# A change to a kernel

A Trainium2 kernel in raw Bass. Each change is traced through the code before it is run; then its result is given, and at the end why.

## The kernel

This version passes the check below. Parts that the changes do not touch are left out, as marked.

~~~python
from contextlib import ExitStack
import numpy as np
import concourse.bass as bass
from concourse import mybir
F32 = mybir.dt.float32
BF16 = mybir.dt.bfloat16
I32 = mybir.dt.int32
U32 = mybir.dt.uint32
ALU = mybir.AluOpType
ACT = mybir.ActivationFunctionType
AX = mybir.AxisListType
P = 128
NB, SEQ, D = 4, 1024, 128
TT = SEQ // P
# ... lines 15 to 34 left out
CH = NB * P
# ... lines 36 to 100 left out
def build(nc, a, out):
    ctx = ExitStack()
    with ctx:
# ... lines 104 to 108 left out
        idf = sb("idf", [P, P])
# ... lines 110 to 121 left out
        class Norm:
            def __init__(self, name, slots=1, since=0):
                s = lambda n: ctx.enter_context(nc.semaphore(f"{name}_{n}"))
# ... lines 125 to 199 left out
        with ExitStack() as sc:
# ... lines 201 to 244 left out
            xtr = sb("xtr", [P, CH], F32, sc)
            flat = xtr[:, 0:4 * 4 * 3 * HG].rearrange("p (a n) -> p a n", a=4)
            warmed = xtr[:, CH - 1:CH]
# ... lines 248 to 308 left out
            xns0 = [xn[:], Psum[:, 1, 0, 0:CH].rearrange("p (b d) -> p b d", b=NB)]
# ... lines 310 to 313 left out
            def _(sp):
# ... lines 315 to 326 left out
                sp.dma_start(idf[:], a["c_idf"]).then_inc(ld_f, 16)
# ... lines 328 to 369 left out
            def _(pe):
# ... lines 371 to 404 left out
                def norms_turned(n, c, alone):
# ... lines 406 to 408 left out
                    for u in range(4):
                        last = nc.tensor.transpose(W[BANK[k]][:, u * P:(u + 1) * P], rows_n[:, u * P:(u + 1) * P], idf[:])
# ... lines 411 to 444 left out
                def route_rows(n):
# ... lines 446 to 448 left out
                    for u in range(NB):
                        last = nc.tensor.transpose(W[BANK["XR"]][:, u * P:(u + 1) * P], X[:, first_tile + u, b, :], idf[:])
# ... lines 451 to 553 left out
                def masses_turned(t, p, ahead):
# ... lines 555 to 562 left out
                    for u in range(4):
                        last = nc.tensor.transpose(W[1][:, u * P:(u + 1) * P], rows_d[:, u * P:(u + 1) * P], idf[:])
# ... lines 565 to 615 left out
                def turned(h):
# ... lines 617 to 619 left out
                    for b in range(NB):
                        last = nc.tensor.transpose(S[h % 2][:, b * P:(b + 1) * P], xns0[h % 2][:, b, :], idf[:])
# ... lines 622 to 625 left out
                for s in range(STEPS + 1):
                    prepare(0, 0, 0, f"{s}a", True)
                    prepare(0, 0, 0, f"{s}b", True)
                    if s == 2:
# ... lines 630 to 632 left out
                        nc.tensor.transpose(O[:, 0:H * NNULL], nk2[:].rearrange("p a d -> p (a d)"), idf[0:H * NNULL, 0:H * NNULL]).then_inc(null_t, 1)
# ... lines 634 to 652 left out
            def _(act):
# ... lines 654 to 741 left out
                def settled(h):
# ... lines 743 to 750 left out
                    nc.scalar.activation(to, S[h % 2][:, 0:CH].rearrange("p (b n) -> p b n", b=NB), ACT.Copy,
# ... lines 752 to 778 left out
            def _(dve):
# ... lines 780 to 919 left out
                    dve.wait_ge(x_sum, PAST_SUM + 4 * NG * (b + 1))
                    if m:
                        dve.wait_ge(early.done, m)
                    hold(dve)
                    early.vector_stats(dve, X[:, first_tile:first_tile + NB, b], m)
                def route_apply(t):
                    m, b, first_tile = HALF_AT[t]
                    early.vector_apply(dve, X[:, first_tile:first_tile + NB, b], X[:, first_tile:first_tile + NB, b], m)
                def route_pick(n):
                    m = HALF_AT[n - 1][0]
                    dve.wait_ge(prep_mm, prepared(n, "XL"))
                    if m:
                        dve.wait_ge(rq_ok, m)
                    hold(dve)
                    rows = lambda x: x.rearrange("p (b e) -> p b e", e=E0)
                    first_of(dve, rows(W[BANK["XL"]][:, 0:NB * E0]), rtop[:, 0], req[:], rkey[:], rtop[:, 1], rhot[:], rpick, m,
                             rows(rank[:, 0:NB * E0]), E0)
                    dve.sem_inc(prep_ev[BANK["XL"]], 1)
                def route_place(n):
                    m, b, first_tile = HALF_AT[n - 1]
                    wide = NB * E0
                    dve.wait_ge(prep_mm, prepared(n, "XK"))
                    dve.wait_ge(rh_ok, m + 1)
                    hold(dve)
                    nc.vector.tensor_tensor(rspot[:, 0], W[BANK["XK"]][:, 0:wide].rearrange("p (b e) -> p b e", e=E0),
                                            held[:].unsqueeze(1).broadcast_to([P, NB, E0]), ALU.add).then_inc(rp_ok, 1)
                    dve.wait_ge(rp_ok, m + 1)
                    hold(dve)
                    nc.vector.tensor_tensor(held[:], held[:], W[BANK["XK"]][:, wide:wide + E0], ALU.add).then_inc(rh_ok, 1)
                    nc.vector.tensor_tensor(rspot[:, 1], rspot[:, 0], rhot[:], ALU.mult).then_inc(rq_ok, 1)
                    dve.wait_ge(rh_ok, m + 2)
                    dve.sem_inc(prep_ev[BANK["XK"]], 1)
                    dve.wait_ge(rq_ok, m + 1)
                    with nc.allow_low_precision("row numbers"):
                        nc.vector.tensor_reduce(place[:, first_tile:first_tile + NB, b], rspot[:, 1], AX.X, ALU.add).then_inc(rd_ok, 1)
                def masses_out(t, p):
                    dve.wait_ge(out_mm, formed(t, p, 0))
                    hold(dve)
                    nc.vector.tensor_copy(rows_d[:], W[0][:]).then_inc(out_ev[0], 1)
                def shares_out(t, p):
                    dve.wait_ge(out_mm, formed(t, p, 1))
                    hold(dve)
                    nc.vector.reciprocal(rden[:, p], W[1][:].rearrange("p (u j x) -> p u j x", u=4, j=4)[:, :, :, 0]).then_inc(out_ev[1], 1)
                def outputs_out(t, p, half_):
                    for hh in range(2):
                        dve.wait_ge(out_mm, formed(t, p, 2 + 2 * half_ + hh))
                        if hh == 0:
                            dve.wait_ge(out_ev[1], stored(t, p, 1, 1))
                            dve.wait_ge(x_sum, PAST_SUM + 4 * t + 2 * p + half_ - 1)
                        hold(dve)
                        nc.vector.tensor_tensor(part[:, half_, hh], W[hh][:].rearrange("p (u d) -> p u d", u=4),
                                                rden[:, p, :, 2 * half_ + hh].unsqueeze(2).broadcast_to([P, 4, D]),
                                                ALU.mult).then_inc(out_ev[hh], 1)
                def gather(t, p, half_):
                    b = t // NG
                    dve.wait_ge(out_ev[0], stored(t, p, 0, half_ + 2))
                    dve.wait_ge(out_ev[1], stored(t, p, 1, half_ + 2))
                    hold(dve)
                    nc.vector.tensor_tensor(part[:, half_, 0], part[:, half_, 0], part[:, half_, 1], ALU.add).then_inc(summed, 1)
                    dve.wait_ge(summed, 4 * t + 2 * p + half_ + 1)
                    hold(dve)
                    x = X[:, 4 * half_:4 * half_ + 4, bass.ds(b, 1), :].rearrange("p u a d -> p (u a) d")
                    nc.vector.tensor_tensor(x, x, part[:, half_, 0], ALU.add).then_inc(x_sum, 1)
                def turn(t, r, ahead):
                    past = not isinstance(t, int) or t
                    for s in range(STEPS):
                        if s == 0 and past:
                            prepare(t, r, "18a")
                            add(t - 1, 1, NKT - 1)
                            gather(t - 1, 0, 0)
                            gather(t - 1, 0, 1)
                        if s in (5, 6) and past:
                            gather(t - 1, 1, s - 5)
                        if s == 1 and past:
                            masses_out(t - 1, 1)
                        if s in (3, 4) and past:
                            outputs_out(t - 1, 1, s - 3)
                        if s == 10:
                            masses_out(t, 0)
                        if s in (12, 13):
# ... lines 1000 to 1006 stand in the diff
                            shares_out(t - 1, 1)
                        if s == 11:
                            shares_out(t, 0)
                        if ahead:
                            prepare(t + 1, 1 - r, f"{s}b")
                        for k in late.get(s, ()):
                            add(t, k // NKT, k % NKT)
                        if t in HALF_AT and s == 2:
                            route_stats(t)
                        if t in HALF_AT and s == 5:
                            route_apply(t)
                def finish(t):
                    add(t, 1, NKT - 1)
                    gather(t, 0, 0)
                    gather(t, 0, 1)
                    masses_out(t, 1)
                    shares_out(t, 1)
                    for half_ in range(2):
                        outputs_out(t, 1, half_)
                        gather(t, 1, half_)
                nc.vector.memset(zero[:], 0.0).then_inc(zero_ok, 1)
                nc.vector.memset(half[:, 0, :], -0.5)
                nc.vector.memset(half[:, 1, :], 0.5).then_inc(consts, 1)
                nc.vector.memset(ones[:], 1.0)
                nc.vector.memset(xT[:, :, 0:NNULL], 0.0).then_inc(consts, 1)
                dve.wait_ge(ld_x[0], 16)
                for h in range(2):
                    first.vector_stats(dve, half_of(h), h)
                for h in range(2):
                    first.vector_apply(dve, half_of(h), xns0[h], h)
                dve.wait_ge(ld_c, LDC)
                dve.wait_ge(ld_w, LDW)
                nc.vector.scalar_tensor_tensor(scl[:, 2:3], scl[:, 0:1], ATT_SCALE, scl[:, 1:2], ALU.mult, ALU.mult).then_inc(scale_ok, 1)
                dve.wait_ge(scale_ok, 1)
                nc.vector.tensor_scalar(sums[:, 0, 2:4], sums[:, 0, 0:2], scl[:, 2:3], scl[:, 2:3], ALU.mult, ALU.mult).then_inc(consts, 1)
                nc.vector.tensor_scalar(lim[:, 0:1], scl[:, 2:3], -1.0, None, ALU.mult).then_inc(lim_ok, 1)
                dve.wait_ge(lim_ok, 1)
                nc.vector.tensor_tensor(lim[:, 1:2], lim[:, 0:1], scl[:, 2:3], ALU.max).then_inc(lim_ok, 1)
                nc.vector.memset(rows_n[:, 0:P], 1.0)
                dve.wait_ge(lim_ok, 2)
                dve.wait_ge(ld_f, 32)
                nc.vector.tensor_scalar(rows_n[:, P:2 * P], idf[:], lim[:, 1:2], None, ALU.mult).then_inc(lim_ok, 1)
                nc.vector.tensor_tensor(nks[:, 1, :], nks[:, 0, :], nks[:, 0, :], ALU.mult).then_inc(null_ss, 1)
                dve.wait_ge(null_ss, 1)
                nc.vector.tensor_reduce(nkss[:, 0:1], nks[:, 1, :], AX.X, ALU.add).then_inc(null_ss, 1)
                dve.wait_ge(null_ss, 2)
                nc.vector.tensor_scalar(nkss[:, 0:1], nkss[:, 0:1], 1e-24, None, ALU.max).then_inc(null_ss, 1)
                dve.wait_ge(null_rn, 1)
                nc.vector.tensor_scalar(nk2[:], nks[:, 0, :].unsqueeze(1).broadcast_to([H * NNULL, 2, DH]), nkss[:, 1:2], None,
                                        ALU.mult).then_inc(null_k, 1)
                dve.wait_ge(ld_r, 32)
                nc.vector.tensor_copy(held[:], eoff).then_inc(rh_ok, 1)
                for h in range(2, TT):
                    if h % 2 == 0:
                        dve.wait_ge(ld_x[h // 2], 16)
                    first.vector_stats(dve, half_of(h), h)
                dve.wait_ge(g_mm, 1)
                nc.vector.tensor_tensor(w1m[:], S[0][:, 0:D], blk[:], ALU.mult).then_inc(g_ok, 1)
                dve.wait_ge(m_mm, 1)
                nc.vector.tensor_reduce(lim[:, 2:3], S[1][:, 512:512 + P], AX.X, ALU.max).then_inc(lim_ok, 1)
                nc.vector.tensor_copy(w1q[:, 1, :], S[1][:, 0:D]).then_inc(m_ok, 1)
                dve.wait_ge(lim_ok, 4)
                keys = tabs[:, FLAT[0]:, 0:KEYS]
                nc.vector.tensor_scalar(keys, keys, lim[:, 2:3], None, ALU.subtract).then_inc(lim_ok, 1)
                for s in range(STEPS + 1):
                    prepare(0, 0, f"{s}a")
                    prepare(0, 0, f"{s}b")
                    for h in DVE_LAPS.get(s, ()):
                        dve.wait_ge(xnt_mm, h - 1)
                        hold(dve)
                        first.vector_apply(dve, half_of(h), xns0[h % 2], h)
                turn(0, 0, True)
                for i in range(TURNS // 2 - 1):
                    turn(2 * i + 1, 1, True)
                    turn(2 * i + 2, 0, True)
                turn(TURNS - 1, 1, False)
                finish(TURNS - 1)
            @block.gpsimd
            def _(pool):
                def tables(n, r):
# ... lines 1087 to 1158 left out
        gu0 = sb("gu0", [P, E0, 2 * I0])
        dw0 = sb("dw0", [P, E0, NK0, D])
        gw1 = sb("gw1", [P, NE1 * I1])
# ... lines 1162 to 1171 left out
        with ExitStack() as sc:
# ... lines 1173 to 1180 left out
            xts = sb("xts0", [P, 2, CH], F32, sc)
# ... lines 1182 to 1201 left out
            B = [ps(f"B{i}", [P, 512], F32, sc) for i in range(8)]
            T, R0, RK, TOT = B[0:2], B[2:4], B[4:6], B[6:8]
            G, U, XP, HP, YP = B[0:2], B[2:4], B[4], B[5:7], B[7]
# ... lines 1205 to 1216 left out
                for i in range((NBLK - 8) // 4):
                    for r in range(4):
                        step(4 * i + (r + 6), (r + 2) % 4, lambda d: i + (r + 6 + d) // 4)
                for s in range(NBLK - 2, NBLK + 1):
                    step(s, s % 4, lambda d: (s + d) // 4)
            def real(j):
                return not isinstance(j, int) or 0 <= j < NBLK
            def since(engine, sem, n, scale=1):
                if not isinstance(n, int) or n > 0:
                    engine.wait_ge(sem, scale * n)
            @block.sync
            def _(sp):
                sp.dma_start(gu0[:], a["gu0"]).then_inc(ld_g, 16)
                sp.dma_start(dw0[:], a["dw0"]).then_inc(ld_g, 16)
                sp.dma_start(rw1[:], a["rw1"]).then_inc(ld_3, 16)
                sp.dma_start(gb1[:], a["gb1"].partition_broadcast(P)).then_inc(ld_3, 16)
                sp.dma_start(ob1[:], a["ob1"].partition_broadcast(P)).then_inc(ld_3, 16)
                for dst, src in ((gw1, "gw1"), (uw1, "uw1"), (dw1, "dw1"), (sel1, "c_sel1")):
                    sp.dma_start(dst[:], a[src].bitcast(dst.dtype)).then_inc(ld_3, 16)
                sp.wait_ge(cnt, 9)
                sp.wait_ge(put, 16 * TT * NB)
                sp.wait_ge(st_zy, 16 * TURNS)
                def rows(t, j):
                    at = sp.value_load(r_of[0:1, bass.ds(j, 1)], min_val=0, max_val=(E0 * FULL + GAP) // P - 1)
                    return t.rearrange("(k p) d -> p k d", p=P)[:, bass.ds(at, 1), :].rearrange("p k d -> p (k d)")
                def load(j, ph):
                    since(sp, x_mm, j - 3)
                    sp.dma_start(xb[:, ph, :], rows(xg, j)).then_inc(ld_xb[ph], 16)
                def store(j, ph):
                    sp.wait_ge(y_ev, j + 1)
                    sp.dma_start(rows(yg, j), yb[:, ph, :]).then_inc(st_y[ph], 16)
                for j in range(8):
                    load(j, j % 4)
                    if j >= 6:
                        store(j - 6, (j - 6) % 4)
                for i in range((NBLK - 8) // 4):
                    for r in range(4):
                        load(4 * i + (r + 8), r)
                        store(4 * i + (r + 2), (r + 2) % 4)
                for j in range(NBLK - 6, NBLK):
                    store(j, j % 4)
            @block.tensor
            def _(pe):
                def turned(c):
                    pe.wait_ge(norms[c % 2].done, nr(c) + 1)
                    if c >= 2:
                        pe.wait_ge(t_ok, c - 1)
                    for b in range(NB):
                        last = nc.tensor.transpose(T[c % 2][:, b * P:(b + 1) * P], X[:, NB * c + b, NB - 1, :], idf[:])
                    last.then_inc(t_mm, 1)
                def logits(c):
                    pe.wait_ge(t_ok, c + 1)
                    if c >= 2:
                        pe.wait_ge(pick, 5 * c - 8)
                    for b in range(NB):
                        last = nc.tensor.matmul(R0[c % 2][:, b * E0:(b + 1) * E0], xts[:, c % 2, b * P:(b + 1) * P], rw0[:],
                                                start=True, stop=True)
                    last.then_inc(r0_mm, 1)
                def ranks(c):
                    pe.wait_ge(pick, 5 * c + 5)
                    if c >= 2:
                        pe.wait_ge(rk_ok, c - 1)
                        pe.wait_ge(hold_ok, c - 1)
                    hot = hot0[:, c % 2].rearrange("p b e -> p (b e)")
                    nc.tensor.matmul(RK[c % 2][:, 0:NB * E0], tri[:, 0, :], hot, start=True, stop=False)
                    for b in range(1, NB):
                        nc.tensor.matmul(RK[c % 2][:, b * E0:NB * E0], tri[:, 1, :], hot[:, 0:(NB - b) * E0],
                                         start=False, stop=b == NB - 1)
                    for b in range(NB):
                        last = nc.tensor.matmul(TOT[c % 2][:, 0:E0], tri[:, 1, :], hot[:, b * E0:(b + 1) * E0],
                                                start=b == 0, stop=b == NB - 1)
                    last.then_inc(rk_mm, 1)
                for c in range(RG + 2):
                    if c < RG:
                        turned(c)
                    if 1 <= c <= RG:
                        logits(c - 1)
                    if c >= 2:
                        ranks(c - 2)
                pe.wait_ge(ld_g, 32)
# ... lines 1297 to 1302 stand in the diff
                    nc.tensor.transpose(XP[:, 0:P], xb[:, ph, :], idf[:]).then_inc(x_mm, 1)
                def expert(j):
                    return pe.value_load(e_of[0:1, bass.ds(j, 1)], min_val=0, max_val=E0 - 1)
                def gate_up(j, ph):
                    e = expert(j)
                    pe.wait_ge(x_ev, j + 1)
                    since(pe, hid_ok, j - 1)
                    w = gu0[:, bass.ds(e, 1), :].rearrange("p a n -> p (a n)")
                    nc.tensor.matmul(G[ph % 2][:, 0:I0], xbt[:, ph % 2, :], w[:, 0:I0], start=True, stop=True).then_inc(g_mm2, 1)
                    nc.tensor.matmul(U[ph % 2][:, 0:I0], xbt[:, ph % 2, :], w[:, I0:], start=True, stop=True).then_inc(u_mm, 1)
                def turn_hid(j, ph):
                    pe.wait_ge(hid_ok, j + 1)
                    since(pe, h_ev, j - 1)
                    for k, (at, n) in enumerate(KB0):
                        last = nc.tensor.transpose(HP[ph % 2][0:n, k * P:(k + 1) * P], hid[:, ph % 2, at:at + n], idf[:])
                    last.then_inc(h_mm, 1)
                def down(j, ph):
                    e = expert(j)
                    pe.wait_ge(h_ev, j + 1)
                    since(pe, y_ev, j)
                    for k, (at, n) in enumerate(KB0):
                        last = nc.tensor.matmul(YP[:, 0:D], hts[0:n, ph % 2, k, :],
                                                dw0[0:n, bass.ds(e, 1), k, :].rearrange("p a d -> p (a d)"),
                                                start=k == 0, stop=k == NK0 - 1)
                    last.then_inc(dn, 1)
                def step(s, ph, lap):
                    if real(s + 1):
                        gate_up(s + 1, (ph + 1) % 4)
                    if real(s + 2):
                        turn(s + 2, (ph + 2) % 4, lap(2))
                    if real(s):
                        turn_hid(s, ph)
                    if real(s - 1):
                        down(s - 1, (ph + 3) % 4)
                steady(pe, step)
            @block.scalar
            def _(act):
                for c in range(RG):
                    act.wait_ge(t_mm, c + 1)
                    if c >= 2:
                        act.wait_ge(r0_mm, c - 1)
                    nc.scalar.copy(xts[:, c % 2, :], T[c % 2][:]).then_inc(t_ok, 1)
                def step(s, ph, lap):
                    if real(s + 1):
                        j, k = s + 1, (ph + 1) % 2
                        act.wait_ge(g_mm2, j + 1)
                        since(act, hid_ok, j - 1)
                        nc.scalar.activation(sg[:, k, :], G[k][:, 0:I0], ACT.Silu).then_inc(sil, 1)
                    if real(s + 2):
                        j, k = s + 2, ph % 2
                        act.wait_ge(x_mm, j + 1)
                        since(act, u_mm, j - 1)
                        nc.scalar.copy(xbt[:, k, :], XP[:, 0:P]).then_inc(x_ev, 1)
                    if real(s):
                        act.wait_ge(h_mm, s + 1)
                        since(act, dn, s - 1)
                        nc.scalar.copy(hts[:, ph % 2].rearrange("p k n -> p (k n)"), HP[ph % 2][:, 0:NK0 * P]).then_inc(h_ev, 1)
                steady(act, step)
            @block.vector
            def _(dve):
                def pick_of(c):
                    if c >= 2:
                        dve.wait_ge(rk_mm, c - 1)
                    dve.wait_ge(r0_mm, c + 1)
                    first_of(dve, R0[c % 2][:, 0:NB * E0].rearrange("p (b e) -> p b e", b=NB), top0[:, 0, :], eq0[:], key0[:],
                             top0[:, 1, :], hot0[:, c % 2], pick, c, rank[:, 0:NB * E0].rearrange("p (b e) -> p b e", b=NB), E0)
                def place_of(c):
                    dve.wait_ge(rk_mm, c + 1)
                    if c:
                        dve.wait_ge(hold_ok, c)
                    nc.vector.tensor_tensor(spot[:, 0], RK[c % 2][:, 0:NB * E0].rearrange("p (b e) -> p b e", b=NB),
                                            held[:].unsqueeze(1).broadcast_to([P, NB, E0]), ALU.add).then_inc(rk_ok, 1)
                    dve.wait_ge(rk_ok, c + 1)
                    nc.vector.tensor_tensor(spot[:, 1], spot[:, 0], hot0[:, c % 2], ALU.mult).then_inc(spot_ok, 1)
                    nc.vector.tensor_tensor(held[:], held[:], TOT[c % 2][:, 0:E0], ALU.add).then_inc(hold_ok, 1)
                    dve.wait_ge(spot_ok, c + 1)
                    with nc.allow_low_precision("row numbers"):
                        nc.vector.tensor_reduce(place[:, NB * c:NB * c + NB, NB - 1], spot[:, 1], AX.X, ALU.add).then_inc(dst_ok, 1)
                def group(c):
                    return X[:, NB * c:NB * c + NB, NB - 1, :]
# ... lines 1383 to 1414 left out
                for k in range(2):
                    nc.vector.memset(HP[k][KB0[-1][1]:P, (NK0 - 1) * P:NK0 * P], 0.0)
                def step(s, ph, lap):
                    if real(s + 1):
# ... lines 1419 to 1422 left out
                        nc.vector.tensor_tensor(hid[:, k, :], sg[:, k, :], U[k][:, 0:I0], ALU.mult).then_inc(hid_ok, 1)
# ... lines 1424 to 1430 left out
            def _(pool):
# ... lines 1432 to 1439 left out
        with ExitStack() as sc:
# ... lines 1441 to 1445 left out
            XT = sb("XT", [P, 2, CH], F32, sc)
            comb1 = sb("comb1", [3 * NE1, 2, CH], BF16, sc)
            xts = sb("xts", [P, CH], F32, sc)
            sg = sb("sg", [P, 2, CH], F32, sc)
            hid = sb("hid", [P, 3, CH], F32, sc)
            ys = sb("ys", [P, CH], F32, sc)
# ... lines 1452 to 1460 left out
            ots1 = sb("ots1", [P, CH], F32, sc)
# ... lines 1462 to 1472 left out
            raw = sb("raw", [P, 2, CH], F32, sc)
            xs = sb("xs", [P, NB, D], F32, sc)
            G = [ps(f"G3{i}", [P, CH], F32, sc) for i in range(2)]
            U = [ps(f"U3{i}", [P, CH], F32, sc) for i in range(2)]
            M = ps("M3", [P, CH], F32, sc)
            Y = ps("Y3", [P, CH], F32, sc)
            W = ps("W3", [P, 2, CH], F32, sc)
# ... lines 1480 to 1483 left out
            C = W[0:3 * NE1, 0, 0:CH // 2].bitcast(BF16)
# ... lines 1485 to 1499 left out
            LAG, LEAD = 2, 3
            KS = NJ1 * TT
# ... lines 1502 to 1514 left out
            def _(sp):
# ... lines 1516 to 1520 left out
            def _(pe):
                def rows_turned(c):
# ... lines 1523 to 1525 left out
                    for b in range(NB):
                        last = nc.tensor.transpose(T[:, b, :], x2[:, b, :], idf[:])
# ... lines 1528 to 1530 left out
                    wait_some(pe, yb_ok, c)
                    for b in range(NB):
                        last = nc.tensor.matmul(QV[:, b, :], xts[:, b * P:(b + 1) * P],
                                                w1q[:].rearrange("p a d -> p (a d)"), start=True, stop=True)
                    last.then_inc(qv_mm, 1)
                def sums_turned(c):
                    pe.wait_ge(o1_ok, 2 * c + 2)
                    pe.wait_ge(qv_ok, c + 1)
                    wait_some(pe, x3_ok, c)
                    wait_some(pe, c_ok, c)
                    for b in range(NB):
                        last = nc.tensor.transpose(T[:, b, :], o1[:, b, :], idf[:])
                    last.then_inc(o_mm, 1)
                def form(c):
                    pe.wait_ge(ots_ok, c + 1)
                    pe.wait_ge(qv_ok, c + 1)
                    wait_some(pe, lg_ok, c)
                    wait_some(pe, x5_ok, c - 1)
                    for b in range(NB):
                        last = nc.tensor.matmul(Y1[:, b, :], ots1[:, b * P:(b + 1) * P], ow1[:], start=True, stop=True)
                    last.then_inc(y_mm, 1)
                def normed_turned(c):
                    pe.wait_ge(norm2.done, c + 1)
                    pe.wait_ge(qv_ok, min(c + 2, TT))
                    wait_some(pe, c_ok, c)
                    pe.wait_ge(ots_ok, c + 1)
                    for b in range(NB):
                        last = nc.tensor.transpose(T[:, b, :], X[:, c, b, :], idf[:])
                    last.then_inc(x3_mm, 1)
                def route(c):
                    pe.wait_ge(x3_ok, c + 1)
                    pe.wait_ge(yb_ok, c + 1)
                    pe.wait_ge(qv_ok, min(c + 2, TT))
                    wait_some(pe, x5_ok, c - 1)
                    for b in range(NB):
                        last = nc.tensor.matmul(R[:, b, :], XT[:, c % 2, b * P:(b + 1) * P], rw1[:], start=True, stop=True)
                    last.then_inc(r_mm, 1)
                def combine(c):
                    pe.wait_ge(w3_ok, 3 * c + 3)
                    pe.wait_ge(x3_ok, c + 1)
                    pe.wait_ge(ots_ok, c + 1)
                    pe.wait_ge(x2_ok, min(c + 2, TT))
                    for b in range(NB):
                        last = nc.tensor.transpose(C[:, b * P:(b + 1) * P],
                                                   w3[:, b, :, :].rearrange("p a e -> p (a e)"), idb[:])
                    last.then_inc(c_mm, 1)
                def gate_up(c, j):
                    n, k = ROWS[j], NJ1 * c + j
                    if j == 0:
                        pe.wait_ge(x3_ok, c + 1)
                    wait_some(pe, prod_ok, k - 1)
                    for w, o in ((gw1, G), (uw1, U)):
                        last = nc.tensor.matmul(o[k % 2][0:n, :], w[:, j * P:j * P + n], XT[:, c % 2, :], start=True, stop=True)
                    last.then_inc(gu5, 1)
                def share(c, j):
                    k = NJ1 * c + j
                    if j == 0:
                        pe.wait_ge(c_ok, c + 1)
                    wait_some(pe, hid5_ok, k)
                    nc.tensor.matmul(M[:], sel1[:, j, :], comb1[:, c % 2, :], start=True, stop=True).then_inc(m5, 1)
                def down(k):
                    c, j = k // NJ1, k % NJ1
                    if j == 0:
                        wait_some(pe, ys5_ok, c)
                    pe.wait_ge(hid5_ok, k + 1)
                    nc.tensor.matmul(Y[:], dw1[0:ROWS[j], j, :], hid[0:ROWS[j], k % 3, :], start=j == 0,
                                     stop=j == NJ1 - 1).then_inc(dn5, 1)
                def last_turned(c):
                    pe.wait_ge(ys5_ok, c + 1)
                    pe.wait_ge(qv_ok, min(c + 3, TT))
                    pe.wait_ge(yb_ok, min(c + 2, TT))
                    pe.wait_ge(lg_ok, min(c + 2, TT))
                    wait_some(pe, x5_ok, c)
                    for b in range(NB):
                        last = nc.tensor.transpose(T5[:, b, :], ys[:, b * P:(b + 1) * P], idf[:])
                    last.then_inc(y5_t, 1)
                def slot(u, j):
                    n, i = net_slot(u, j)
                    k = NJ1 * n + i
                    if live(n):
                        gate_up(n, i)
                    if j == 0 and live(u - 1):
                        form(u - 1)
                    if i == 0 and live(n):
                        combine(n)
                    if 0 <= k - LAG < KS:
                        down(k - LAG)
                    if j == 0 and live(u):
                        rows_turned(u)
                    if live(n):
# ... lines 1621 to 1626 stand in the diff
                        normed_turned(u - 1)
                    if j == 3 and live(u - 1):
# ... lines 1629 to 1635 stand in the diff
                def rows_normed(c):
                    wait_some(act, yb_pre, c)
                    wait_some(act, x2_mm, c)
                    norm.scalar_apply(act, X[:, c], x2, n2(c))
                def rows_home(c):
                    act.wait_ge(x2_mm, c + 1)
                    wait_some(act, qv_mm, c)
                    nc.scalar.copy(xts[:].rearrange(TOK, b=NB), T).then_inc(x2_ok, 1)
                def queries_values(c):
                    act.wait_ge(qv_mm, c + 1)
                    wait_some(act, pr_ok, 2 * c)
                    wait_some(act, dif_ok, c)
                    nc.scalar.copy(qv[:].rearrange("p a b d -> p b a d"),
                                   QV.rearrange("p b (a d) -> p b a d", a=2)).then_inc(qv_ok, 1)
                def squares(c):
                    act.wait_ge(dif_ok, c + 1)
                    wait_some(act, dist_ok, c)
                    nc.scalar.activation(sqd[:], dif[:], ACT.Square).then_inc(sqd_ok, 1)
                def exponentials(c):
                    act.wait_ge(dist_ok, c + 1)
                    act.wait_ge(init, 3)
                    wait_some(act, wn_ok, c)
                    at = 0
                    for t in range(NB - 1):
                        n = NB - 1 - t
                        w = dist[:, at:at + n, :]
                        nc.scalar.activation(wf[:, t, t + 1:NB, :], w, ACT.Exp, scale=-(DH1 ** -0.5))
                        last = nc.scalar.activation(wf[:, t + 1:NB, t, :], w, ACT.Exp, scale=-(DH1 ** -0.5))
                        at += n
                    last.then_inc(wf_ok, 1)
                def sums_home(c):
                    act.wait_ge(o_mm, c + 1)
                    wait_some(act, y_mm, c)
                    nc.scalar.copy(ots1[:].rearrange(TOK, b=NB), T).then_inc(ots_ok, 1)
                def normed_home(c):
                    act.wait_ge(x3_mm, c + 1)
                    if c >= 2:
                        act.wait_ge(gu5, NJ1 * (c - 1))
                        act.wait_ge(r_mm, c - 1)
                    nc.scalar.copy(XT[:, c % 2, :].rearrange(TOK, b=NB), T).then_inc(x3_ok, 1)
                def sigmoids(c):
                    act.wait_ge(lg_ok, c + 1)
                    wait_some(act, ex1_ok, c)
                    nc.scalar.activation(sc1[:, 1], sc1[:, 0], ACT.Exp, scale=-1.0).then_inc(ex_ok, 1)
                def shares_home(c):
                    act.wait_ge(c_mm, c + 1)
                    if c >= 2:
                        act.wait_ge(m5, NJ1 * (c - 1))
                    nc.scalar.copy(comb1[:, c % 2, :], C).then_inc(c_ok, 1)
                def silu(c, j):
                    n, k = ROWS[j], NJ1 * c + j
                    act.wait_ge(gu5, k + 1)
                    wait_some(act, prod_ok, k - 1)
                    nc.scalar.activation(sg[0:n, k % 2, :], G[k % 2][0:n, :], ACT.Silu).then_inc(silu5, 1)
                def net_home(c):
                    act.wait_ge(dn5, NJ1 * c + NJ1)
                    wait_some(act, y5_t, c)
                    nc.scalar.copy(ys[:], Y[:]).then_inc(ys5_ok, 1)
                def slot(u, j):
                    if j == 0 and live(u):
                        rows_normed(u)
                    n, i = net_slot(u, j)
                    if j == 8 and live(u - 2):
                        net_home(u - 2)
                    if j == 2 and live(u):
                        queries_values(u)
                    if j == 3 and live(u):
                        squares(u)
                    if j == 1 and live(u - 3):
                        norm1.scalar_apply(act, xs, X[:, u - 3], n4(u - 3))
                    if live(n):
                        silu(n, i)
                    if i == 0 and live(n):
                        shares_home(n)
                    if j == 0 and live(u):
                        rows_home(u)
                    if j == 1 and live(u - 1):
                        norm2.scalar_apply(act, y2, X[:, u - 1], u - 1)
                    if j == 2 and live(u - 1):
                        normed_home(u - 1)
# ... lines 1716 to 1723 left out
            def _(dve):
# ... lines 1725 to 1818 left out
                def gated(c, j):
                    n, k = ROWS[j], NJ1 * c + j
                    dve.wait_ge(silu5, k + 1)
                    nc.vector.tensor_tensor(raw[0:n, k % 2, :], sg[0:n, k % 2, :], U[k % 2][0:n, :],
                                            ALU.mult).then_inc(prod_ok, 1)
                def shared(c, j):
# ... lines 1825 to 1828 left out
                    nc.vector.tensor_tensor(hid[0:n, k % 3, :], raw[0:n, k % 2, :], M[0:n, :],
# ... lines 1830 to 1875 left out
            def _(pool):
# ... lines 1877 to 1903 left out
    engine.nop(nofuse=True)
def layout(x):
# ... lines 1906 to 1909 left out
    down = x["L0_ffn_down_w"].transpose(0, 2, 1)
    dw0 = np.zeros((P, E0 * NK0, D), np.float32)
    for e in range(E0):
        for k, (at, rows) in enumerate(KB0):
            dw0[:rows, e * NK0 + k] = down[e, at:at + rows]
    both = lambda ew, sw: np.concatenate([ew, sw[None]], axis=0)
# ... lines 1916 to 1923 left out
    return {
# ... lines 1925 to 1932 left out
        "gu0": f(np.concatenate([x["L0_ffn_gate_w"], x["L0_ffn_up_w"]], axis=1).transpose(2, 0, 1)),
# ... lines 1934 to 1937 left out
        "gw1": f(gate), "uw1": f(up), "dw1": dw1,
# ... lines 1939 to 1954 left out
~~~

## The check

Each version is built for the chip and then run in the instruction-level simulator with its race detector on. The run must end, and the outputs must be finite and agree with the reference within bounds. A version can fail by a data race, a semaphore race, a deadlock, NaN or inf, wrong values, a read of memory that it has not written, or a refusal by the build. The simulator fills memory that was never written with NaN and refuses most reads of bytes that still belong to an earlier tile. The race detector takes semaphore waits and drains, with what follows from them, as order. Queue order serves between TensorE's matmuls and transposes, except in the row-tile case below; on another engine it does not order a compute instruction's write after an earlier compute instruction's read, whatever the distance. It also counts as data races, when nothing orders them, two engines on one PSUM bank and 32-partition quadrant, reads included; two matmuls from different row tiles of one tiling mode into one bank and quadrant; and two Pool instructions in which different Q7 cores both read or both write the same 16 partitions, the cores being counted from each operand's start partition. A wait on an engine's compute instruction covers its earlier compute instructions. Most reads of SBUF or PSUM bytes last written under another tensor's name are refused, padding included.

## Change 1, to the kernel above

~~~diff
--- before.py
+++ after.py
@@ -1000,7 +1000,7 @@
                             outputs_out(t, 0, s - 12)
                         if ahead:
                             prepare(t + 1, 1 - r, f"{s}a")
-                        late = {12: (), 13: (11, 12), 16: (15,)}
+                        late = {12: (), 13: (11,), 14: (), 15: (12, 13), 16: (14, 15)}
                         if s and (s - 1) % NKT and s not in late:
                             add(t, (s - 1) // NKT, (s - 1) % NKT)
                         if s == 2 and past:
@@ -1297,6 +1297,8 @@
                 pe.wait_ge(cnt, 9)
                 pe.wait_ge(hold_ok, RG)
                 pe.wait_ge(rk_ok, RG)
+                for _ in range(7):
+                    nc.tensor.matmul(HP[0][:], idf[:], gu0[:, 0, 0:512], start=True, stop=True)
                 def turn(j, ph, lap):
                     pe.wait_ge(ld_xb[ph], 16 * (lap + 1))
                     since(pe, x_ev, j)
@@ -1621,6 +1623,8 @@
                         share(n, i)
                     if j == 1 and live(u):
                         project(u)
+                    if (u, j) == (0, 1):
+                        keep_warm(9)
                     if j == 8 and live(u - 2):
                         last_turned(u - 2)
                     if j == 2 and live(u - 1):
@@ -1629,7 +1633,11 @@
                         route(u - 1)
                     if j == 8 and live(u):
                         sums_turned(u)
+                def keep_warm(n):
+                    for _ in range(n):
+                        nc.tensor.matmul(M[:], idf[:], gw1[:, 0:CH], start=True, stop=True)
                 pe.wait_ge(ld_3, 16 * 7)
+                keep_warm(11)
                 periods(slot)
             @block.scalar
             def _(act):
~~~

### Trace

1. The hunks, in order.
- Hunk 1 changes `late` in the DVE `turn`: the `add` calls for k = 12 to 14 move to later steps.
- Hunk 2 adds seven matmuls in the second phase on TensorE, writing all of `HP[0]` from `idf` and `gu0[:, 0, 0:512]`, before `turn` is defined. They increment nothing.
- Hunk 3a calls `keep_warm(9)` at slot (0, 1) of the third phase.
- Hunk 3b defines `keep_warm`, which writes `M[:]` from `idf` and `gw1[:, 0:CH]`, and calls it 11 times before `periods(slot)`.

2. Hunk 1: is any `add` lost, doubled or reordered? Before: s=13 gave 11 and 12, s=14 gave 13, s=15 gave 14, s=16 gave 15. After: s=13 gives 11, s=14 none, s=15 gives 12 and 13, s=16 gives 14 and 15. A step listed in `late` skips its default `add`, so each of 11 to 15 still occurs once, in ascending order. No count changes. Whether TensorE needs k = 12 before something that DVE awaits at step 14 depends on `add`, `prepare` and the TensorE lines, which are left out. This stays an unproved deadlock risk.

3. Hunk 2, operands. `gu0` is loaded by a DMA on `ld_g`, and `dw0` by another; `pe.wait_ge(ld_g, 32)` just above covers both in full. `idf` was loaded in the first phase and is used by `turned` already. The output is [128, 512] fp32, 2 KiB, one bank, so it meets the one-bank limit. The width 2*I0 is in a left-out line.

4. Hunk 2, earlier users of the bank. `HP` is `B[5:7]`, so `HP[0]` is `B[5]`; `RK` is `B[4:6]`, so `B[5]` is also `RK[1]`. Its readers are `place_of(c)` for odd c, each incrementing `rk_ok`. `pe.wait_ge(rk_ok, RG)` waits for all of them. The earlier writes to `RK[1]` are TensorE's own, in issue order. That overlap closes.

5. Hunk 2, the other user of `HP[0]`. On DVE, after the routing loop: `nc.vector.memset(HP[k][KB0[-1][1]:P, (NK0 - 1) * P:NK0 * P], 0.0)` for k = 0 and 1. For k = 0 it writes the last partitions of `B[5]`, in a column block of that bank. The new matmuls write partitions 0 to 127 and columns 0 to 511, so they cover those very bytes. Before the change TensorE's first write to `HP[0]` was in `turn_hid(0, ...)`, after `pe.wait_ge(hid_ok, j + 1)`. `hid_ok` comes from the DVE product in `step`, which stands behind the memset in DVE's queue, so its wait covered the memset.

6. Is the memset ordered before the seven matmuls? TensorE's waits ahead of them are `ld_g` 32, `cnt` 9, `hold_ok` RG and `rk_ok` RG. `rk_ok` and `hold_ok` are raised in `place_of`, before the memset; completion of an earlier DVE instruction does not cover a later one. The memset carries no increment, and what follows it on DVE is only `def step` and the expert steps. For `cnt` to help, its ninth increment would have to follow the memset. The lines that raise `cnt` are left out, but DVE's expert products need `U`, which TensorE writes only past the `cnt` wait, so an increment behind them could not release TensorE.

7. Is the order the other way, matmuls before memset? The matmuls have no `then_inc`; the first TensorE increment behind them in the queue is `x_mm` or a later one. DVE would have to wait on one of those before the memset. No printed DVE line does so; lines 1383 to 1414 are left out, and they lie between `group` and the memset. Nothing printed orders the pair in either direction. It is also a same-bank, same-quadrant access by two engines: the Trainium skill's PSUM page says that hardware neither arbitrates nor stalls there, and raises `PSUM_COLLISION`.

8. Would the values suffer anyway? `act` copies all of `HP`'s NK0*P columns into `hts`, pad included, but `down` reads only `hts[0:n]`. If the matmuls land last, the pad holds finite weights that are unused. So the fault is the missing order, not wrong numbers.

9. Hunk 3. `ld_3` receives seven DMAs (`rw1`, `gb1`, `ob1` and four in the loop), so `16 * 7` covers `gw1`. `keep_warm` is defined before its first call. `M` is one 512-column bank of its own; its readers, `shared` on DVE, come after `share` writes it. At (0, 1) chunk 0 has not been through `normed_turned`: `normed_turned(u - 1)` runs in u = 1, so no `share` can yet be live. `share` later writes with `start=True`, so stale sums do not survive. This closes for the printed lines.

10. Weighing: hunk 3 closes, hunk 1 is open only through unseen lines. The warm-up matmuls into `HP[0]` against DVE's memset of the same bytes have no order between them, whatever the timing. The forecast is a data race on that PSUM bank.

Verdict before the run: it fails with a data race (chance of passing: 7 in 100).

### Result

The version failed with a data race.

~~~text
PsumBankConflict: PSUM bank conflict (core 0): PE WRITE(B5) and the earlier DVE WRITE(B5) both use PSUM bank 5, partitions 96-127, and nothing orders them: the earlier instruction is DVE instruction #1431 and engine PE is only synchronized with DVE instructions through #1430.
Prior Instruction I-20495 : DVE Memset out=[dt.float32@B5_set+49408:[[512, 32], [1, 128]]] mode=Const constant=0 
Current Instruction I-17442 :  PE Matmult wait:S[rk_ok]>=2 out=[dt.float32@B5_set:[[512, 128], [1, 512]]] in=[dt.float32@gu0_set:[[5632, 128], [1, 512]], dt.float32@idf_set:[[128, 128], [1, 128]]] start_tensor_calc=True stop_tensor_calc=True tile_size=(128, 128) tile_position=(0, 0) 
~~~

## Trying a fix

Steps 5 to 7 found it: the memset is DVE instruction #1431, TensorE is synchronized only through #1430, and its `rk_ok` wait is for 2. The warm-up needs a bank without pending users; `G[0]` is `B[0]`, whose ACT reads the `t_ok` waits in `logits` already cover.

~~~diff
--- before.py
+++ after.py
@@ -1299,5 +1299,5 @@
                 pe.wait_ge(rk_ok, RG)
                 for _ in range(7):
-                    nc.tensor.matmul(HP[0][:], idf[:], gu0[:, 0, 0:512], start=True, stop=True)
+                    nc.tensor.matmul(G[0][:], idf[:], gu0[:, 0, 0:512], start=True, stop=True)
                 def turn(j, ph, lap):
                     pe.wait_ge(ld_xb[ph], 16 * (lap + 1))
~~~

The seven matmuls leave `B[5]`, so the memset again meets only writes behind `hid_ok`. In `B[0]` the next printed user is `gate_up`, which starts afresh on TensorE before raising `g_mm2` for ACT. A left-out access to `B[0]` is unlikely. The first fault may have hidden a deadlock or race from the moved `add` calls, or a left-out user of `M`; these are the main remaining risks, and passing is the likelier outcome. Chance of passing: 86 in 100.

The patched version passed the check.

The run confirms that the seven matmuls into `G[0]` race with nothing in the simulator; the patched version was not run on a chip. The patch cures the fault, adds no wait and gives up no part of the change. `YP`, which is `B[7]`, was another place, its printed reads covered by `hold_ok`. "meets only writes behind `hid_ok`" is false: `ranks(c)` for odd c writes `B[5]` too, earlier and ordered by `rk_mm`.

## Why change 1 failed

The deciding rule comes from the check: a wait on an engine's compute instruction covers its earlier compute instructions, not the next one. Before the change, TensorE's first write to `HP[0]` as such stood in `turn_hid`, behind `pe.wait_ge(hid_ok, j + 1)`, whose increments come after the memset on DVE.

The PSUM page of the Trainium skill gives status 1004 for two engines overlapping in one bank and quadrant. So a run on a chip can end with that error when the two overlap (not run).

The trace in hindsight. Steps 5 to 7 decided it. One detail of step 1 is false: `keep_warm(11)` is one call that issues 11 matmuls, not 11 calls; nothing later rests on it. Step 6 left the source of `cnt` unseen; the message settles that TensorE's waits together stop short of the memset. Step 7 left open a DVE wait in unprinted lines; "nothing orders them" closes that. Step 2's deadlock doubt rested on left-out `add` and `prepare`; the patched version keeps that `late` table unchanged and passes, so the doubt ends for this check. The patched version also keeps both `keep_warm` calls on `M`, in line with step 9. Step 8's remark that values would survive was not tested by the runs.

To carry over. When warm-up matmuls are added into a PSUM bank that looks idle, list every other engine's accesses to that bank in the quadrants that the matmuls write, one-off memsets included, and check that each is ordered with them. For an earlier access, TensorE must wait, directly or through other waits, on an increment at or behind it on that engine's queue, made by a compute instruction or a drain, or standing behind a wait or drain that covers the access. For a later one, that engine must wait in the same way on such an increment at or behind the matmuls on TensorE's queue; a bare `nop` or `sem_inc` behind them does not cover them.
